# A change to a kernel

A Trainium2 kernel in raw Bass. Each change is traced through the code before it is run; then its result is given, and at the end why.

## The inputs

The reference program's inputs, by name, type and shape:

~~~text
x: float32 [1250, 512]
src: int32 [20000]
dst: int32 [20000]
L0_gnn_W: float32 [512, 512]
L0_gnn_a: float32 [1024, 1]
L0_gnn_base_w: float32 [512, 512]
L0_gnn_spline_w: float32 [512, 512, 8]
L1_gnn_W: float32 [3, 512, 512]
L1_gnn_b: float32 [3, 512]
L1_gnn_gamma: float32 [3, 512]
L1_gnn_beta: float32 [3, 512]
~~~

## The kernel

This version passes the check below. Parts that the changes do not touch are left out, as marked.

~~~python
from contextlib import ExitStack
import concourse.bass as bass
from concourse import mybir
F32 = mybir.dt.float32
F32R = mybir.dt.float32r
F16 = mybir.dt.float16
I32 = mybir.dt.int32
ALU = mybir.AluOpType
ACT = mybir.ActivationFunctionType
AX = mybir.AxisListType.X
P = 128
N = 1250
D = 512
E = 20000
LAYERS = 3
NT = -(-N // P)
NP = NT * P
DC = D // P
NG = 3
G = 418
NGP = NG * G
TAIL = N - (NT - 1) * P
LASTG = N - (NG - 1) * G
HALF = NP // 2
HB = HALF // 2
SUB = P // 2
STEPS = NP // SUB
WIN = 10
CHUNKS = 160
WINDOWS = CHUNKS // WIN
EP = CHUNKS * P
NO_NODE = 4096
ROWS = 125
ROWLEN = E // ROWS
SPL = 8
KB = SPL + 1
BLK = DC * D
INV_STEP = 2.5
LEAK = 0.2
EPS = 1e-5
PAIR = 2
UNITS = KB * DC // PAIR
SUNITS = SPL * DC // PAIR
RING = 6
EARLY = 2
AHEAD = 4
YB = 4
def build(nc, x, xT, src_c, dst_c, dst_flat, W, a, wk, gwT, gvec, outT):
    x1_dram = nc.dram_tensor("x1_scratch", (D, N), F32, kind="Internal").ap()
    with ExitStack() as ctx:
        def sem(name):
            return ctx.enter_context(nc.semaphore(name))
        base = 16512
        used = {}
        def at(name, col, shape, dt):
            size = 1
            for s in shape:
                size *= s
            size = size * (2 if dt == F16 else 4)
            used[name] = (col, col + -(-size // 4))
            return nc.alloc_sbuf_tensor_at(name, [P, *shape], dt, offset=base + 4 * col)
        Z1, Z2, Z3, Z4, Z5 = 0, 12800, 31232, 36352, 50432
        CT = at("CT", Z1, [NT, NP], F16)
# ... lines 64 to 66 left out
        XT = at("XT", Z1, [DC, NGP], F32)
        CF = at("CF", Z1, [NT, NP], F32R)
        WKf = at("WKf", Z2, [KB, BLK], F32)
        WKh = at("WKh", Z2, [KB, 2, BLK], F16)
        XH = at("XH", Z2, [DC, NP], F32R)
        XL = at("XL", Z2 + 5120, [DC, NP], F32R)
        GWf = at("GWf", Z2 + 10240, [DC, D], F32)
        GWH = at("GWH", Z2 + 12288, [DC, D], F32R)
        GWL = at("GWL", Z2 + 14336, [DC, D], F32R)
        C9 = at("C9", Z2 + 16384, [NP], F16)
        XR = at("XR", Z2, [DC, NGP], F32)
        hx = at("hx", Z3, [NT, D], F32)
        EX = at("EX", Z3, [3, NP], F32)
        EX1 = at("EX1", Z3 + 3 * NP, [NP], F32)
        AGG = at("AGG", Z3, [DC, NGP], F32)
        Z = at("Z", Z3, [DC, NGP], F32)
        hH = at("hH", Z4, [NT, D], F16)
        hL = at("hL", Z4 + 2560, [NT, D], F16)
        OS = at("OS", Z4 + 5120, [2, WIN, HALF], F16)
        AL = at("AL", Z4 + 5120, [NT, NP], F16)
        U = at("U", Z4 + 5120, [NP], F32)
        SCR = at("SCR", Z4 + 6400, [NP], F32)
        MSK = at("MSK", Z4 + 7680, [2, NP], F16)
        DG = at("DG", Z4 + 8960, [2, NT, P], F32)
        DG2 = at("DG2", Z4 + 11520, [NT, P], F32)
        OD = at("OD", Z4 + 11520, [2, P, WIN], F16)
        WAB = at("WAB", Z4 + 12800, [2, D], F32)
        PQ = at("PQ", Z4 + 11520, [2, NP], F32)
        WS = at("WS", Z4 + 11520, [2, BLK // 2], F32)
        UC = PAIR * G
        kv, ka, kb, kc01, kd = (at(f"k{n}", Z4 + i * 2 * UC, [2, UC], F32) for i, n in enumerate("vabcd"))
        kc2 = at("kc2", Z1 + DC * NGP, [UC], F32)
        kc = [kc01[:, 0, :], kc01[:, 1, :], kc2[:, :]]
        BHL = at("BHL", Z4 + 10 * UC, [RING, 2, PAIR, G], F16)
# ... lines 101 to 106 left out
        YH = at("YH", Z4, [NT, D], F32R)
        YL = at("YL", Z4 + 5120, [NT, D], F32R)
        z5 = [Z5]
        def small(name, shape, dt=F32):
            h = at(name, z5[0], shape, dt)
            z5[0] = -(-used[name][1] // 8) * 8
            return h
# ... lines 114 to 126 left out
        cen = small("cen", [SPL])
        tiny = small("tiny", [2])
        mv = small("mv", [3, NT])
# ... lines 130 to 134 left out
        wsc = small("wsc", [4])
# ... lines 136 to 141 left out
        dvb = small("dvb", [NP])
# ... lines 143 to 153 left out
        JC = at("JC", Z4 + 5120, [STEPS, CHUNKS], F32)
        JW = at("JW", Z4 + 2560, [2 * DC, D], F16)
        JH = at("JH", Z4 + 5120, [2 * NT, D], F16)
        dsti2 = at("dsti2", Z4, [CHUNKS], I32)
        rowd = at("rowd", Z4 + 160, [ROWLEN], F32)
        DVD = at("DVD", dvb_at, [NT, P], F32)
        tot = at("tot", Z4 + 320, [4, STEPS + 2], F32)
        RDN = at("RDN", Z4 + 13568, [G], F32)
        bank = ctx.enter_context(nc.psum_tensor("bank", [P, 8, 512], F32))
        LNQ = [lnq[:, :], lnq1[:, :]]
        WSR = [WS[:, 0, :], WS[:, 1, :], WS3[:, :]]
# ... lines 165 to 194 left out
        dvb_set = sem("dvb_set")
# ... lines 196 to 199 left out
        dv_spread = sem("dv_spread")
# ... lines 201 to 224 left out
        agg_out = sem("agg_out")
# ... lines 226 to 233 left out
        k_abs = sem("k_abs")
        k_clip = sem("k_clip")
        k_sq = sem("k_sq")
        k_cubea = sem("k_cubea")
        k_cubeb = sem("k_cubeb")
        k_val = sem("k_val")
        k_silu = sem("k_silu")
        k_high = sem("k_high")
        k_low = sem("k_low")
        k_used = sem("k_used")
        kan_copied = sem("kan_copied")
# ... lines 245 to 260 left out
        y_low = sem("y_low")
        z_done = sem("z_done")
        z_out = sem("z_out")
# ... lines 264 to 268 left out
        def each(ap, n):
            return bass.AP(ap.tensor, ap.offset, [ap.ap[0], [0, n], ap.ap[1]])
        def wide(ap, m):
            return bass.AP(ap.tensor, ap.offset, [ap.ap[0], ap.ap[1], [0, m]])
        block = ctx.enter_context(nc.Block())
        @block.sync
        def _(sp):
# ... lines 276 to 283 left out
            sp.dma_start(hx[:, 0:NT - 1, :], x[0:(NT - 1) * P, :].rearrange("(t p) d -> p t d", p=P)).then_inc(x_in, 16)
            sp.dma_start(hx[0:TAIL, NT - 1, :], x[(NT - 1) * P:N, :]).then_inc(x_in, 16)
            for i in range(KB):
                if i >= 1:
                    sp.wait_ge(wk_in, 16 * i)
                sp.dma_start(WKf[:, i, :].rearrange("p (c o) -> p c o", c=DC),
                             wk[i * D:(i + 1) * D, :].rearrange("(c p) o -> p c o", p=P)).then_inc(wk_in, 16)
            sp.dma_start(gpar[:, :, :, :], gvec).then_inc(gpar_in, 16)
            sp.wait_ge(agg_unit, (DC + 1) * NG)
            sp.dma_start(XT[:, :, 0:N], xT.rearrange("(c p) n -> p c n", p=P)).then_inc(xT_in, 16)
            for l in range(LAYERS):
                if l > 0:
                    sp.wait_ge(gw_low, l)
                else:
                    sp.wait_ge(k_used, (NG - 1) * UNITS + RING + PAIR * 6)
                sp.dma_start(GWf[:, :, :], gwT[l].rearrange("(c p) o -> p c o", p=P)).then_inc(gw_in, 16)
                if l == 0:
                    sp.wait_ge(kan_copied, NG + 1)
                    sp.dma_start(x1_dram.rearrange("(c p) n -> p c n", p=P), XT[:, :, 0:N]).then_inc(x1_out, 16)
            sp.wait_ge(y_done, LAYERS * NT)
            sp.wait_ge(x1_out, 16)
            sp.dma_start(XR[:, :, 0:N], x1_dram.rearrange("(c p) n -> p c n", p=P)).then_inc(xr_in, 16)
            for c in range(DC):
                sp.wait_ge(out_set, c + 1)
                sp.dma_start(outT[c * P:(c + 1) * P, :], Z[:, c, 0:N]).then_inc(stored, 16)
            sp.wait_ge(stored, 16 * DC)
        @block.gpsimd
        def _(pool):
# ... lines 312 to 323 left out
            for j in range(NT):
                pool.wait_ge(att_high, j + 1)
                nc.gpsimd.tensor_tensor(AL[:, j, :], EX[:, j % 3, :], CT[:, j, :], ALU.subtract).then_inc(att_low, 1)
            for n in range(2 * KB):
                pool.wait_ge(wk_scaled, 2 * (n // 2) + 2)
                pool.wait_ge(wk_high, n + 1)
                part = slice(n % 2 * (BLK // 2), (n % 2 + 1) * (BLK // 2))
                nc.gpsimd.tensor_tensor(WKh[:, n // 2, 1, part], WSR[n % 3], WKh[:, n // 2, 0, part], ALU.subtract
                                        ).then_inc(wk_low, 1)
            pool.wait_ge(dvc_set, 1)
            pool.wait_ge(wk_low, 2 * KB)
            nc.gpsimd.tensor_tensor(DVD[:, :, :], each(ident[:, :], NT), wide(dvc[:, :], P), ALU.mult
                                    ).then_inc(dv_diag, 1)
            pool.wait_ge(agg_unit, (DC + 1) * NG)
            nc.gpsimd.memset(XT[:, :, N:NGP], 0.0).then_inc(xpad_set, 1)
            with pool.Fori(0, NG) as g:
                for u in range(SUNITS):
                    pool.wait_ge(k_sq, g * SUNITS + (u + 1))
                    nc.gpsimd.tensor_tensor(kd[:, u % 2, :], kd[:, u % 2, :], kb[:, u % 2, :], ALU.mult
                                            ).then_inc(k_cubeb, 1)
            def split_weights(l):
                pool.wait_ge(gw_high, l + 1)
                nc.gpsimd.tensor_tensor(GWL[:, :, :], GWf[:, :, :], GWH[:, :, :].bitcast(F32), ALU.subtract
                                        ).then_inc(gw_low, 1)
            pool.wait_ge(k_used, (NG - 1) * UNITS + RING + PAIR * 8)
            split_weights(0)
            pool.wait_ge(k_used, NG * UNITS + RING)
            nc.gpsimd.memset(XH[:, :, NGP:NP].bitcast(F32), 0.0).then_inc(xpads_zero, 1)
            nc.gpsimd.memset(XL[:, :, NGP:NP].bitcast(F32), 0.0).then_inc(xpads_zero, 1)
            for t in range(NT):
                pool.wait_ge(cf_copied, t + 1)
                d = CF[:, t, t * P:(t + 1) * P]
                nc.gpsimd.tensor_tensor(d, d.bitcast(F32), ident[:, :], ALU.add).then_inc(cf_set, 1)
            for l in range(1, LAYERS):
                pool.wait_ge(y_done, NT * l)
                split_weights(l)
        @block.scalar
        def _(act):
            act.wait_ge(wa_spread, 1)
            nc.scalar.copy(WAB[:, :, :], bank[:, 4:6, :]).then_inc(wa_set, 1)
            def copy_sub(t, half, n):
                act.wait_ge(sub_counted, n + 2)
                for s in range(2):
                    src = bank[s * SUB:(s + 1) * SUB, 2 * half:2 * half + 2, 0:HB]
                    dst = CT[half * SUB:(half + 1) * SUB, t:t + 1, s * HALF:(s + 1) * HALF]
                    ins = nc.scalar.copy(dst.rearrange("p a (b c) -> p (a b) c", b=2), src)
                ins.then_inc(sub_copied, 1)
            def statistics(t):
                act.wait_ge(x_in, 32)
                act.wait_ge(wa_set, 1)
                for i in range(2):
                    nc.scalar.activation(bank[:, 4 + i, :], hx[:, t + i, :], ACT.Identity, accum_out=mv[:, 0, t + i:t + i + 1])
                act.drain()
                nc.scalar.mul(mv[:, 1, t:t + 2], mv[:, 0, t:t + 2], -1.0 / D)
                act.drain()
                for i in range(2):
                    nc.scalar.activation(bank[:, 4 + i, :], hx[:, t + i, :], ACT.Square, bias=mv[:, 1, t + i:t + i + 1],
                                         accum_out=mv[:, 2, t + i:t + i + 1])
                act.drain()
            def activations(t):
                act.wait_ge(ln_rows, 1)
                for i in (t, t + 1):
                    nc.scalar.activation(hx[:, i, :], hx[:, i, :], ACT.Relu, bias=lnr[:, 1, i:i + 1],
                                         scale=lnr[:, 0, i:i + 1]).then_inc(h_rows, 1)
                for i in (t, t + 1):
                    act.wait_ge(h_rows, i + 1)
                    nc.scalar.copy(hH[:, i, :], hx[:, i, :]).then_inc(h_high, 1)
# ... lines 391 to 428 left out
            def exponentials(j):
                if j >= 3:
                    act.wait_ge(att_low, j - 2)
                if j >= 2:
                    act.wait_ge(att_f32, j - 1)
                nc.scalar.activation(EX[:, j % 3, :], PQ[:, 0, :], ACT.Exp, bias=mx[:, 4, j:j + 1])
                nc.scalar.activation(EX2[j % 2], PQ[:, 1, :], ACT.Exp, bias=mx[:, 5, j:j + 1]).then_inc(exps, 1)
            exponentials(0)
            for j in range(NT):
                if j + 1 < NT:
                    exponentials(j + 1)
                act.wait_ge(att_f32, j + 1)
                nc.scalar.copy(CT[:, j, :], EX[:, j % 3, :]).then_inc(att_high, 1)
            act.wait_ge(wscale_set, 1)
            act.wait_ge(att_f32, NT)
            for i in range(KB):
                for n in (2 * i, 2 * i + 1):
                    if n >= 3:
                        act.wait_ge(wk_low, n - 2)
                    part = slice(n % 2 * (BLK // 2), (n % 2 + 1) * (BLK // 2))
                    nc.scalar.mul(WSR[n % 3], WKf[:, i, part], wsc[:, 0:1]).then_inc(wk_scaled, 1)
                for n in (2 * i, 2 * i + 1):
                    act.wait_ge(wk_scaled, n + 1)
                    part = slice(n % 2 * (BLK // 2), (n % 2 + 1) * (BLK // 2))
                    nc.scalar.copy(WKh[:, i, 0, part], WSR[n % 3]).then_inc(wk_high, 1)
            nc.scalar.activation(mv[:, 1, 0:1], tiny[:, 0:1], ACT.Abs)
            act.wait_ge(agg_out, NG * DC)
            with act.Fori(0, NG) as g:
                def distance(u):
                    act.wait_ge(agg_out, NG * DC)
                    src = AGG[:, PAIR * (u % 2):PAIR * (u % 2) + PAIR, bass.ds(g * G, G)]
                    nc.scalar.activation(kv[:, u % 2, :].rearrange("p (c n) -> p c n", c=PAIR), src, ACT.Abs,
                                         bias=cen[:, u // 2:u // 2 + 1], scale=INV_STEP).then_inc(k_abs, 1)
                def high(u):
                    act.wait_ge(k_used, g * UNITS + (u + 1))
                    nc.scalar.copy(BHL[:, u % RING, 0, :, :], kc[u % 3].rearrange("p (c n) -> p c n", c=PAIR)
                                   ).then_inc(k_high, 1)
                distance(0)
                for u in range(SUNITS):
                    if u + 1 < SUNITS:
                        distance(u + 1)
                    if u >= 2:
                        act.wait_ge(k_val, g * SUNITS + (u - 1))
                        high(u - 2)
                    act.wait_ge(k_clip, g * SUNITS + (u + 1))
                    act.wait_ge(k_low, g * UNITS + (u + 1))
                    nc.scalar.activation(kc[u % 3], ka[:, u % 2, :], ACT.Square, scale=(1.0 / 6.0) ** 0.5)
                    nc.scalar.activation(kd[:, u % 2, :], kb[:, u % 2, :], ACT.Square, scale=(4.0 / 6.0) ** 0.5
                                         ).then_inc(k_sq, 1)
                for u in range(SUNITS, UNITS):
                    act.wait_ge(k_low, g * UNITS + (u + 1))
                    act.wait_ge(k_val, g * SUNITS + (u - 1))
                    high(u - 2)
                    src = AGG[:, PAIR * (u % 2):PAIR * (u % 2) + PAIR, bass.ds(g * G, G)]
                    nc.scalar.activation(kc[u % 3].rearrange("p (c n) -> p c n", c=PAIR), src, ACT.Silu
                                         ).then_inc(k_silu, 1)
                for u in range(SUNITS, UNITS):
                    act.wait_ge(k_silu, g * (UNITS - SUNITS) + (u - SUNITS + 1))
                    high(u)
            def deviation(g):
                act.wait_ge(ln_var, g + 1)
                if g >= 2:
                    act.wait_ge(ln_y, g - 1)
                nc.scalar.activation(rst[:, g % 2, :], bank[:, 6 + g % 2, 0:G], ACT.Sqrt, bias=tiny[:, 1:2],
                                     scale=1.0 / D).then_inc(ln_std, 1)
            def high_part(g):
                act.wait_ge(ln_y, g + 1)
                nc.scalar.activation(XH[:, :, g * G:(g + 1) * G], AGG[:, :, g * G:(g + 1) * G], ACT.Relu
                                     ).then_inc(x_high, 1)
            def squared(g):
                act.wait_ge(ln_dev, g + 1)
                if g >= 2:
                    act.wait_ge(ln_sqadded, g - 1)
                nc.scalar.activation(sq2[:, 1 - g % 2, :, :], AGG[:, :, g * G:(g + 1) * G], ACT.Square).then_inc(ln_sqr, 1)
            nc.scalar.activation(wsc[:, 3:4], tiny[:, 0:1], ACT.Sqrt)
            act.wait_ge(dv_spread, 1)
            nc.scalar.copy(dvb[:, :], bank[:, 5:8, :].rearrange("p b c -> p (b c)")[:, 0:NP]).then_inc(dvb_set, 1)
# ... lines 506 to 508 left out
            act.wait_ge(k_used, (NG - 1) * UNITS + RING + PAIR * 7)
            nc.scalar.copy(GWH[:, :, :], GWf[:, :, :]).then_inc(gw_high, 1)
            deviation(0)
            deviation(1)
            act.wait_ge(k_used, NG * UNITS + RING)
            high_part(0)
            nc.scalar.copy(C9[:, :], C16[:, NT - 1, :]).then_inc(c9_set, 1)
            high_part(1)
            squared(2)
            deviation(2)
            def widen(t):
                act.wait_ge(c9_set, 1)
                act.wait_ge(x1_out, 16)
                act.wait_ge(ln_dev, NG)
                if t >= NT // 2:
                    act.wait_ge(cf_copied, t)
                src = C9[:, :] if t == NT - 1 else C16[:, t, :]
                nc.scalar.copy(CF[:, t, :], src).then_inc(cf_copied, 1)
            def feature_high(l, t):
                act.wait_ge(y_done, l * NT + (t + 1))
                nc.scalar.mul(YH[:, t, :], bank[:, t % YB, :], dvc[:, t:t + 1]).then_inc(y_high, 1)
# ... lines 530 to 556 left out
        def _(dve):
            V = nc.vector
            def diagonals(out, cols, done):
                n = out.shape[1]
                V.tensor_tensor(out, each(ident[:, :], n), wide(cols, P), ALU.mult).then_inc(done, 1)
            V.memset(ones[:, :], 1.0)
            V.memset(ones16[:, :], 1.0)
            V.memset(zero16[:, :], 0.0)
            V.memset(cnt[:, :], 0.0)
            for p in range(SPL):
                V.memset(cen[:, p:p + 1], 0.5 * SPL - 0.5 - p)
            V.memset(tiny[:, 0:1], 1e-30)
            V.memset(tiny[:, 1:2], EPS)
            dve.drain()
            V.memset(wsc[:, :], 0.0).then_inc(consts2_set, 1)
            for i, (free, n) in enumerate(((sub_counted, 2), (g_onehots_used, 2), (sub_copied, 2), (k_used, RING),
                                           (k_low, 3), (kan_copied, 1), (y_low, YB), (z_out, YB))):
# ... lines 574 to 627 left out
            def extract(first, step, buf, done):
                V.tensor_scalar(kwin[:, buf, :], key[:, bass.ds(first, WIN)], koff[:, bass.ds(step, 1)], None,
                                ALU.subtract)
                V.tensor_copy(swin[:, buf, :], srcm[:, bass.ds(first, WIN)]).then_inc(done, 1)
            def destination_rows(buf):
                V.tensor_tensor(OD[:, buf, :, :], iotaw[:, :, :], each(kwin[:, buf, :], P), ALU.is_equal)
            def source_rows(buf, k0, k1, ready):
                for k in range(k0, k1):
                    ins = V.tensor_scalar(OS[:, buf, k, :], iota[:, :], swin[:, buf, k:k + 1], None, ALU.is_equal)
                ins.then_inc(ready, 1)
            def row_scales():
                dve.wait_ge(ln_rowstd, 1)
                V.reciprocal(lnr[:, 0, :], lnr[:, 0, :])
                dve.drain()
                V.tensor_tensor(lnr[:, 1, :], mv[:, 1, :], lnr[:, 0, :], ALU.mult).then_inc(ln_rows, 1)
            bad = dve.value_load(ctl[0:1, STEPS:STEPS + 1], min_val=0, max_val=1 << 20)
            with dve.If(bad > 0):
                def every_window(d):
                    with dve.Fori(0, WINDOWS // 2) as w:
                        for buf in range(2):
                            n = (d * (WINDOWS // 2) + w) * 2 + buf
                            dve.wait_ge(g_onehots_used, n + 1)
                            extract(w * (2 * WIN) + buf * WIN, d, buf, g_window_set)
                            dve.wait_ge(g_window_set, n + 1)
                            destination_rows(buf)
                            source_rows(buf, 0, WIN // 2, g_onehots)
                            source_rows(buf, WIN // 2, WIN, g_onehots)
# ... lines 655 to 662 left out
                def one_window(t):
                    for half in range(2):
                        dve.wait_ge(sub_counted, t * 2 + (half + 1))
                        dve.wait_ge(window_set, t * 2 + (half + 1))
                        destination_rows(half)
                        source_rows(half, 0, WIN // 2, onehots)
                        first = dve.value_load(ctl[0:1, bass.ds(t * 2 + (half + 1), 1)], min_val=0, max_val=CHUNKS - WIN)
                        dve.drain()
                        extract(first, t * 2 + (half + 1), 1 - half, window_set)
                        source_rows(half, WIN // 2, WIN, onehots)
# ... lines 673 to 731 left out
            for g in range(NG):
# ... lines 733 to 739 left out
                for c in range(DC):
                    dve.wait_ge(agg_unit, u + 2 + c)
                    V.tensor_tensor(AGG[:, c, g * G:(g + 1) * G], bank[:, (u + 1 + c) % 8, 0:G], RDN[:, :], ALU.mult
                                    ).then_inc(agg_out, 1)
            dve.wait_ge(agg_unit, (DC + 1) * NG)
            def low(g, u):
                dve.wait_ge(k_high, g * UNITS + (u + 1))
                V.tensor_tensor(BHL[:, u % RING, 1, :, :].rearrange("p c n -> p (c n)"), kc[u % 3],
                                BHL[:, u % RING, 0, :, :].rearrange("p c n -> p (c n)"), ALU.subtract).then_inc(k_low, 1)
            def turn(g, u):
                v = (u - 1) % 2
                if u < SUNITS:
                    dve.wait_ge(k_abs, g * SUNITS + (u + 1))
                    V.tensor_scalar(ka[:, u % 2, :], kv[:, u % 2, :], 2.0, 2.0, ALU.min, ALU.subtract)
                    V.tensor_scalar(kb[:, u % 2, :], kv[:, u % 2, :], 1.0, 1.0, ALU.min, ALU.subtract
                                    ).then_inc(k_clip, 1)
                if u >= 1:
                    dve.wait_ge(k_sq, g * SUNITS + u)
                    V.tensor_tensor(kc[(u - 1) % 3], kc[(u - 1) % 3], ka[:, v, :], ALU.mult).then_inc(k_cubea, 1)
                if u >= 2:
                    low(g, u - 2)
                if u >= 1:
                    dve.wait_ge(k_cubea, g * SUNITS + u)
                    dve.wait_ge(k_cubeb, g * SUNITS + u)
                    V.tensor_tensor(kc[(u - 1) % 3], kd[:, v, :], kc[(u - 1) % 3], ALU.subtract).then_inc(k_val, 1)
            def copied(g):
                dve.wait_ge(k_used, g * UNITS + (UNITS + RING))
                dve.wait_ge(xT_in, 16)
                dve.wait_ge(xpad_set, 1)
                for c in range(DC):
                    xc = XT[:, c, bass.ds(g * G, G)]
                    ins = V.scalar_tensor_tensor(xc, bank[:, c, 0:G], wsc[:, 1:2], xc, ALU.mult, ALU.add)
                ins.then_inc(kan_copied, 1)
            def group(g, last):
                for u in range(AHEAD, SUNITS + 1):
                    turn(g, u)
                for u in range(SUNITS - 1, UNITS):
                    low(g, u)
                if not last:
                    for u in range(AHEAD):
                        turn(g + 1, u)
                if not last:
                    copied(g)
            for u in range(AHEAD):
                turn(0, u)
            with dve.Fori(0, NG - 1) as g:
                group(g, False)
            group(NG - 1, True)
            def chunk_sum(out, src, done):
                V.tensor_tensor(out, src[:, 0, :], src[:, 1, :], ALU.add)
                V.tensor_tensor(lnp[:, :], src[:, 2, :], src[:, 3, :], ALU.add)
                dve.drain()
                V.tensor_tensor(out, out, lnp[:, :], ALU.add).then_inc(done, 1)
                dve.drain()
            def added(g):
                if g >= 2:
                    dve.wait_ge(ln_sum, g - 1)
                chunk_sum(lnx[:, g % 2, :], XT[:, :, g * G:(g + 1) * G], ln_added)
            def centered(g):
                dve.wait_ge(ln_sum, g + 1)
                for c in range(DC):
                    ins = V.scalar_tensor_tensor(AGG[:, c, g * G:(g + 1) * G], bank[:, 4 + g % 2, 0:G], -1.0 / D,
                                                 XT[:, c, g * G:(g + 1) * G], ALU.mult, ALU.add)
                ins.then_inc(ln_dev, 1)
            def squares_added(g):
                dve.wait_ge(ln_sqr, g + 1)
                if g >= 2:
                    dve.wait_ge(ln_var, g - 1)
                chunk_sum(LNQ[g % 2], sq2[:, 1 - g % 2, :, :], ln_sqadded)
            def inverse(g):
                dve.wait_ge(ln_std, g + 1)
                V.reciprocal(rst[:, g % 2, :], rst[:, g % 2, :]).then_inc(ln_inv, 1)
            def normalized(g):
                dve.wait_ge(ln_inv, g + 1)
                for c in range(DC):
                    y = AGG[:, c, g * G:(g + 1) * G]
                    ins = V.tensor_tensor(y, y, rst[:, g % 2, :], ALU.mult)
                ins.then_inc(ln_y, 1)
            def split_low(g):
                dve.wait_ge(x_high, g + 1)
                y = slice(g * G, (g + 1) * G)
                V.scalar_tensor_tensor(XL[:, :, y], AGG[:, :, y], 0.0, XH[:, :, y].bitcast(F32), ALU.max, ALU.subtract
                                       ).then_inc(x_low, 1)
            def feature_low(l, t):
                dve.wait_ge(y_high, l * NT + (t + 1))
                V.scalar_tensor_tensor(YL[:, t, :], bank[:, t % YB, :], dvc[:, t:t + 1], YH[:, t, :].bitcast(F32),
                                       ALU.mult, ALU.subtract).then_inc(y_low, 1)
# ... lines 827 to 850 left out
            def finish(l, c, last):
                if last:
                    dve.wait_ge(xr_in, 16)
                    dve.wait_ge(relu_set, l * DC + (c + 1))
                    V.tensor_tensor(Z[:, c, 0:N], Z[:, c, 0:N], XR[:, c, 0:N], ALU.add).then_inc(out_set, 1)
                else:
                    dve.wait_ge(x_high, l * DC + (NG + c + 1))
                    V.tensor_tensor(XL[:, c, 0:NGP], Z[:, c, :], XH[:, c, 0:NGP].bitcast(F32), ALU.subtract
                                    ).then_inc(x_low, 1)
# ... lines 860 to 890 left out
        def _(pe):
# ... lines 892 to 895 left out
            def spread(b0, dg, n, done=None):
                for i in range(n):
                    ins = mm(bank[:, b0 + i // 4, (i % 4) * P:(i % 4 + 1) * P], ones[:, :], dg[:, i, :],
                             start=True, stop=True)
                if done is not None:
                    ins.then_inc(done, 1)
# ... lines 902 to 904 left out
            def count(half, buf, n, ready, used, start, stop):
                for k in range(WIN):
                    if k % (WIN // 2) == 0:
                        pe.wait_ge(ready, n * 2 + (k // (WIN // 2) + 1))
                    for b in range(2):
                        ins = mm(bank[:, 2 * half + b, 0:HB], OD[:, buf, :, k], OS[:, buf, k, b * HB:(b + 1) * HB],
                                 start=(start and k == 0), stop=(stop and k == WIN - 1))
                return ins.then_inc(used, 1)
# ... lines 913 to 960 left out
            def attend(g, k, j):
                cols = slice(g * G, (g + 1) * G)
                if k == 0:
                    parts = [(ones16[:, :], CT), (ones16[:, :], AL)]
                else:
                    fh, fl = (h[:, j, (k - 1) * P:k * P] for h in (hH, hL))
                    parts = [(fh, CT), (fh, AL), (fl, CT)]
                for i, (lhs, m) in enumerate(parts):
                    ins = mm(bank[:, ((DC + 1) * g + k) % 8, 0:G], lhs, m[:, j, cols],
                             start=(j == 0 and i == 0), stop=(j == NT - 1 and i == len(parts) - 1))
                if j == NT - 1:
                    ins.then_inc(agg_unit, 1)
# ... lines 973 to 990 left out
            def means(g):
                pe.wait_ge(ln_added, g + 1)
                if g >= 2:
                    pe.wait_ge(ln_dev, g - 1)
                mm(bank[:, 4 + g % 2, 0:G], ones[:, :], lnx[:, g % 2, :], start=True, stop=True).then_inc(ln_sum, 1)
            def variances(g):
                pe.wait_ge(ln_sqadded, g + 1)
                if g >= 2:
                    pe.wait_ge(ln_std, g - 1)
                mm(bank[:, 6 + g % 2, 0:G], ones[:, :], LNQ[g % 2], start=True, stop=True).then_inc(ln_var, 1)
            def units(g, last):
                for u in range(UNITS):
                    pe.wait_ge(k_low, g * UNITS + (u + 4))
                    if u == 0:
                        pe.wait_ge(kan_copied, g + 1)
                    for o in range(DC):
                        for q in range(PAIR):
                            wcol = (PAIR * (u % 2) + q) * D + o * P
                            wh, wl = (WKh[:, u // 2, i, wcol:wcol + P] for i in range(2))
                            bh, bl = (BHL[:, u % RING, i, q, :] for i in range(2))
                            for i, (lhs, rhs) in enumerate(((wh, bh), (wh, bl), (wl, bh))):
                                ins = mm(bank[:, o, 0:G], lhs, rhs, start=(u == 0 and q == 0 and i == 0),
                                         stop=(u == UNITS - 1 and q == PAIR - 1 and i == 2))
                    ins.then_inc(k_used, 1)
                    if last and u == UNITS - 5:
                        pe.wait_ge(dvb_set, 1)
                        means(0)
                        means(1)
                    if last and u == UNITS - 3:
                        variances(0)
                        variances(1)
            with pe.Fori(0, NG - 1) as g:
                units(g, False)
            units(NG - 1, True)
            means(2)
            pe.wait_ge(xpads_zero, 2)
            pe.wait_ge(kan_copied, NG + 1)
            def feature(t, c):
                xh, xl = (X[:, c, t * P:(t + 1) * P] for X in (XH, XL))
                for i, (lhs, rhs) in enumerate(((xh, GWH), (xh, GWL), (xl, GWH))):
                    ins = mm(bank[:, t % YB, :], lhs, rhs[:, c, :], start=(c == 0 and i == 0),
                             stop=(c == DC - 1 and i == 2))
                if c == DC - 1:
                    ins.then_inc(y_done, 1)
            def layer(l, first):
                pe.wait_ge(gw_low, l + 1)
# ... lines 1037 to 1066 left out
_ORDER = ["x", "xT", "src_c", "dst_c", "dst_flat", "W", "a", "wk", "gwT", "gvec"]
def kernel(**inputs):
# ... lines 1069 to 1072 left out
    src = np.pad(i["src"], (0, EP - E))
# ... lines 1074 to 1089 left out
    aps = [nc.dram_tensor(f"in_{k}", arrays[k].shape, mybir.dt.from_np(arrays[k].dtype), kind="ExternalInput").ap()
           for k in _ORDER]
    out = nc.dram_tensor("outT", (D, N), F32, kind="ExternalOutput").ap()
# ... lines 1093 to 1096 left out
~~~

## The check

Each version is built for the chip and then run in the instruction-level simulator with its race detector on. The run must end, and the outputs must be finite and agree with the reference within bounds. A version can fail by a data race, a semaphore race, a deadlock, NaN or inf, wrong values, a read of memory that it has not written, or a refusal by the build. The simulator fills memory that was never written with NaN and refuses most reads of bytes that still belong to an earlier tile.

## Change 1, to the kernel above

~~~diff
--- before.py
+++ after.py
@@ -40,10 +40,11 @@
 EPS = 1e-5
 PAIR = 2
 UNITS = KB * DC // PAIR
-SUNITS = SPL * DC // PAIR
+HALVES = DC // PAIR
+TWINS = SPL // 2
+TURNS = TWINS * HALVES
 RING = 6
 EARLY = 2
-AHEAD = 4
 YB = 4
 def build(nc, x, xT, src_c, dst_c, dst_flat, W, a, wk, gwT, gvec, outT):
     x1_dram = nc.dram_tensor("x1_scratch", (D, N), F32, kind="Internal").ap()
@@ -72,8 +73,8 @@
         XL = at("XL", Z2 + 5120, [DC, NP], F32R)
         GWf = at("GWf", Z2 + 10240, [DC, D], F32)
         GWH = at("GWH", Z2 + 12288, [DC, D], F32R)
-        GWL = at("GWL", Z2 + 14336, [DC, D], F32R)
-        C9 = at("C9", Z2 + 16384, [NP], F16)
+        GWL = at("GWL", Z2 + 16384, [DC, D], F32R)
+        C9 = at("C9", Z2 + 14336, [NP], F16)
         XR = at("XR", Z2, [DC, NGP], F32)
         hx = at("hx", Z3, [NT, D], F32)
         EX = at("EX", Z3, [3, NP], F32)
@@ -94,10 +95,11 @@
         PQ = at("PQ", Z4 + 11520, [2, NP], F32)
         WS = at("WS", Z4 + 11520, [2, BLK // 2], F32)
         UC = PAIR * G
-        kv, ka, kb, kc01, kd = (at(f"k{n}", Z4 + i * 2 * UC, [2, UC], F32) for i, n in enumerate("vabcd"))
-        kc2 = at("kc2", Z1 + DC * NGP, [UC], F32)
-        kc = [kc01[:, 0, :], kc01[:, 1, :], kc2[:, :]]
-        BHL = at("BHL", Z4 + 10 * UC, [RING, 2, PAIR, G], F16)
+        kx = at("kx", Z4, [9, UC], F32)
+        kr, ka, ks, kb = kx[:, 0:3, :], kx[:, 3:5, :], kx[:, 5:7, :], kx[:, 7:9, :]
+        kh = [at("kh0", Z4 + 7528, [2, UC], F16)[:, :, :], at("kh1", Z1 + DC * NGP, [2, UC], F16)[:, :, :]]
+        km = at("km", Z1 + DC * NGP + 840, [UC], F16)
+        BHL = at("BHL", Z4 + 8368, [RING, 2, PAIR, G], F16)
         sq2 = at("sq2", Z4, [2, DC, G], F32)
         lnx = at("lnx", Z4 + 2 * DC * G, [2, G], F32)
         lnp = at("lnp", Z4 + 2 * DC * G + 840, [G], F32)
@@ -231,11 +233,14 @@
         wk_scaled = sem("wk_scaled")
         wk_high = sem("wk_high")
         wk_low = sem("wk_low")
-        k_abs = sem("k_abs")
+        k_far = sem("k_far")
+        k_near = sem("k_near")
         k_clip = sem("k_clip")
         k_sq = sem("k_sq")
-        k_cubea = sem("k_cubea")
-        k_cubeb = sem("k_cubeb")
+        k_cube = sem("k_cube")
+        k_mask = sem("k_mask")
+        k_upper = sem("k_upper")
+        k_lower = sem("k_lower")
         k_val = sem("k_val")
         k_silu = sem("k_silu")
         k_high = sem("k_high")
@@ -295,7 +300,7 @@
                 if l > 0:
                     sp.wait_ge(gw_low, l)
                 else:
-                    sp.wait_ge(k_used, (NG - 1) * UNITS + RING + PAIR * 6)
+                    sp.wait_ge(k_used, (NG - 1) * UNITS + RING + HALVES + 2 * 2 * HALVES)
                 sp.dma_start(GWf[:, :, :], gwT[l].rearrange("(c p) o -> p c o", p=P)).then_inc(gw_in, 16)
                 if l == 0:
                     sp.wait_ge(kan_copied, NG + 1)
@@ -336,16 +341,10 @@
                                     ).then_inc(dv_diag, 1)
             pool.wait_ge(agg_unit, (DC + 1) * NG)
             nc.gpsimd.memset(XT[:, :, N:NGP], 0.0).then_inc(xpad_set, 1)
-            with pool.Fori(0, NG) as g:
-                for u in range(SUNITS):
-                    pool.wait_ge(k_sq, g * SUNITS + (u + 1))
-                    nc.gpsimd.tensor_tensor(kd[:, u % 2, :], kd[:, u % 2, :], kb[:, u % 2, :], ALU.mult
-                                            ).then_inc(k_cubeb, 1)
             def split_weights(l):
                 pool.wait_ge(gw_high, l + 1)
                 nc.gpsimd.tensor_tensor(GWL[:, :, :], GWf[:, :, :], GWH[:, :, :].bitcast(F32), ALU.subtract
                                         ).then_inc(gw_low, 1)
-            pool.wait_ge(k_used, (NG - 1) * UNITS + RING + PAIR * 8)
             split_weights(0)
             pool.wait_ge(k_used, NG * UNITS + RING)
             nc.gpsimd.memset(XH[:, :, NGP:NP].bitcast(F32), 0.0).then_inc(xpads_zero, 1)
@@ -451,40 +450,78 @@
                     act.wait_ge(wk_scaled, n + 1)
                     part = slice(n % 2 * (BLK // 2), (n % 2 + 1) * (BLK // 2))
                     nc.scalar.copy(WKh[:, i, 0, part], WSR[n % 3]).then_inc(wk_high, 1)
-            nc.scalar.activation(mv[:, 1, 0:1], tiny[:, 0:1], ACT.Abs)
+            nc.scalar.activation(mv[:, 1, 0:1], tiny[:, 0:1], ACT.Silu)
+            act.wait_ge(dv_spread, 1)
+            nc.scalar.copy(dvb[:, :], bank[:, 5:8, :].rearrange("p b c -> p (b c)")[:, 0:NP]).then_inc(dvb_set, 1)
+            def agg_half(g, h):
+                return AGG[:, PAIR * h:PAIR * h + PAIR, g * G:(g + 1) * G]
+            def as_half(ap):
+                return ap.rearrange("p (c n) -> p c n", c=PAIR)
+            def middle(n):
+                g, j, h = n // TURNS, n % TURNS // HALVES, n % HALVES
+                if n >= 3:
+                    act.wait_ge(k_cube, n - 2)
+                nc.scalar.activation(as_half(kr[:, n % 3, :]), agg_half(g, h), ACT.Abs, bias=cen[:, j:j + 1],
+                                     scale=INV_STEP).then_inc(k_far, 1)
+            def nearest(n):
+                act.wait_ge(k_far, n + 1)
+                nc.scalar.activation(kr[:, n % 3, :], kr[:, n % 3, :], ACT.Abs, bias=cen[:, 4:5]).then_inc(k_near, 1)
+            def clipped(n):
+                act.wait_ge(k_near, n + 1)
+                if n >= 2:
+                    act.wait_ge(k_cube, n - 1)
+                nc.scalar.activation(ka[:, n % 2, :], kr[:, n % 3, :], ACT.Relu, bias=cen[:, 5:6], scale=-1.0)
+                nc.scalar.activation(kr[:, n % 3, :], kr[:, n % 3, :], ACT.Relu, bias=cen[:, 6:7], scale=-1.0
+                                     ).then_inc(k_clip, 1)
+            def squares_of(n, i):
+                act.wait_ge(k_clip, n + 1)
+                if i >= 2:
+                    act.wait_ge(k_low, i - 1)
+                nc.scalar.activation(ks[:, i % 2, :], ka[:, n % 2, :], ACT.Square, scale=(1.0 / 6.0) ** 0.5)
+                if n >= 2:
+                    act.wait_ge(k_val, n - 1)
+                nc.scalar.activation(kb[:, n % 2, :], kr[:, n % 3, :], ACT.Square, scale=(4.0 / 6.0) ** 0.5
+                                     ).then_inc(k_sq, 1)
+            def silu_of(g, h, i):
+                if i >= 2:
+                    act.wait_ge(k_low, i - 1)
+                nc.scalar.activation(as_half(ks[:, i % 2, :]), agg_half(g, h), ACT.Silu).then_inc(k_silu, 1)
+            def high(i):
+                g, m = divmod(i, HALVES + TURNS)
+                if m < HALVES:
+                    act.wait_ge(k_silu, g * HALVES + m + 1)
+                    act.wait_ge(k_used, g * UNITS + m + 1)
+                    nc.scalar.copy(BHL[:, m % RING, 0, :, :], as_half(ks[:, i % 2, :])).then_inc(k_high, 1)
+                else:
+                    n = g * TURNS + m - HALVES
+                    act.wait_ge(k_val, n + 1)
+                    if n >= 2:
+                        act.wait_ge(k_lower, n - 1)
+                    nc.scalar.copy(kh[n % 2][:, 0, :], ks[:, i % 2, :]).then_inc(k_high, 1)
             act.wait_ge(agg_out, NG * DC)
-            with act.Fori(0, NG) as g:
-                def distance(u):
-                    act.wait_ge(agg_out, NG * DC)
-                    src = AGG[:, PAIR * (u % 2):PAIR * (u % 2) + PAIR, bass.ds(g * G, G)]
-                    nc.scalar.activation(kv[:, u % 2, :].rearrange("p (c n) -> p c n", c=PAIR), src, ACT.Abs,
-                                         bias=cen[:, u // 2:u // 2 + 1], scale=INV_STEP).then_inc(k_abs, 1)
-                def high(u):
-                    act.wait_ge(k_used, g * UNITS + (u + 1))
-                    nc.scalar.copy(BHL[:, u % RING, 0, :, :], kc[u % 3].rearrange("p (c n) -> p c n", c=PAIR)
-                                   ).then_inc(k_high, 1)
-                distance(0)
-                for u in range(SUNITS):
-                    if u + 1 < SUNITS:
-                        distance(u + 1)
-                    if u >= 2:
-                        act.wait_ge(k_val, g * SUNITS + (u - 1))
-                        high(u - 2)
-                    act.wait_ge(k_clip, g * SUNITS + (u + 1))
-                    act.wait_ge(k_low, g * UNITS + (u + 1))
-                    nc.scalar.activation(kc[u % 3], ka[:, u % 2, :], ACT.Square, scale=(1.0 / 6.0) ** 0.5)
-                    nc.scalar.activation(kd[:, u % 2, :], kb[:, u % 2, :], ACT.Square, scale=(4.0 / 6.0) ** 0.5
-                                         ).then_inc(k_sq, 1)
-                for u in range(SUNITS, UNITS):
-                    act.wait_ge(k_low, g * UNITS + (u + 1))
-                    act.wait_ge(k_val, g * SUNITS + (u - 1))
-                    high(u - 2)
-                    src = AGG[:, PAIR * (u % 2):PAIR * (u % 2) + PAIR, bass.ds(g * G, G)]
-                    nc.scalar.activation(kc[u % 3].rearrange("p (c n) -> p c n", c=PAIR), src, ACT.Silu
-                                         ).then_inc(k_silu, 1)
-                for u in range(SUNITS, UNITS):
-                    act.wait_ge(k_silu, g * (UNITS - SUNITS) + (u - SUNITS + 1))
-                    high(u)
+            for g in range(NG):
+                for h in range(HALVES):
+                    i = g * (HALVES + TURNS) + h
+                    silu_of(g, h, i)
+                    if g == 0:
+                        middle(h)
+                    if i >= 1:
+                        high(i - 1)
+                    if g == 0:
+                        nearest(h)
+                if g == 0:
+                    clipped(0)
+                for t in range(TURNS):
+                    n, i = g * TURNS + t, g * (HALVES + TURNS) + HALVES + t
+                    squares_of(n, i)
+                    if n + 1 < NG * TURNS:
+                        clipped(n + 1)
+                    if n + 2 < NG * TURNS:
+                        middle(n + 2)
+                    high(i - 1)
+                    if n + 2 < NG * TURNS:
+                        nearest(n + 2)
+            high(NG * (HALVES + TURNS) - 1)
             def deviation(g):
                 act.wait_ge(ln_var, g + 1)
                 if g >= 2:
@@ -501,12 +538,10 @@
                     act.wait_ge(ln_sqadded, g - 1)
                 nc.scalar.activation(sq2[:, 1 - g % 2, :, :], AGG[:, :, g * G:(g + 1) * G], ACT.Square).then_inc(ln_sqr, 1)
             nc.scalar.activation(wsc[:, 3:4], tiny[:, 0:1], ACT.Sqrt)
-            act.wait_ge(dv_spread, 1)
-            nc.scalar.copy(dvb[:, :], bank[:, 5:8, :].rearrange("p b c -> p (b c)")[:, 0:NP]).then_inc(dvb_set, 1)
             squared(0)
             squared(1)
             act.wait_ge(gw_in, 16)
-            act.wait_ge(k_used, (NG - 1) * UNITS + RING + PAIR * 7)
+            act.wait_ge(k_used, (NG - 1) * UNITS + RING + HALVES + 3 * 2 * HALVES)
             nc.scalar.copy(GWH[:, :, :], GWf[:, :, :]).then_inc(gw_high, 1)
             deviation(0)
             deviation(1)
@@ -563,14 +598,14 @@
             V.memset(ones16[:, :], 1.0)
             V.memset(zero16[:, :], 0.0)
             V.memset(cnt[:, :], 0.0)
-            for p in range(SPL):
-                V.memset(cen[:, p:p + 1], 0.5 * SPL - 0.5 - p)
+            for k, v in enumerate([1.5 - j for j in range(TWINS)] + [-2.0, 2.0, 1.0]):
+                V.memset(cen[:, k:k + 1], v)
             V.memset(tiny[:, 0:1], 1e-30)
             V.memset(tiny[:, 1:2], EPS)
             dve.drain()
             V.memset(wsc[:, :], 0.0).then_inc(consts2_set, 1)
             for i, (free, n) in enumerate(((sub_counted, 2), (g_onehots_used, 2), (sub_copied, 2), (k_used, RING),
-                                           (k_low, 3), (kan_copied, 1), (y_low, YB), (z_out, YB))):
+                                           (kan_copied, 1), (y_low, YB), (z_out, YB))):
                 V.memset(junk[:, i:i + 1], 0.0).then_inc(free, n)
             dve.wait_ge(edges_in, 48)
             V.tensor_copy(dstf[:, :], dsti[:, :])
@@ -742,49 +777,81 @@
                     V.tensor_tensor(AGG[:, c, g * G:(g + 1) * G], bank[:, (u + 1 + c) % 8, 0:G], RDN[:, :], ALU.mult
                                     ).then_inc(agg_out, 1)
             dve.wait_ge(agg_unit, (DC + 1) * NG)
-            def low(g, u):
-                dve.wait_ge(k_high, g * UNITS + (u + 1))
-                V.tensor_tensor(BHL[:, u % RING, 1, :, :].rearrange("p c n -> p (c n)"), kc[u % 3],
-                                BHL[:, u % RING, 0, :, :].rearrange("p c n -> p (c n)"), ALU.subtract).then_inc(k_low, 1)
-            def turn(g, u):
-                v = (u - 1) % 2
-                if u < SUNITS:
-                    dve.wait_ge(k_abs, g * SUNITS + (u + 1))
-                    V.tensor_scalar(ka[:, u % 2, :], kv[:, u % 2, :], 2.0, 2.0, ALU.min, ALU.subtract)
-                    V.tensor_scalar(kb[:, u % 2, :], kv[:, u % 2, :], 1.0, 1.0, ALU.min, ALU.subtract
-                                    ).then_inc(k_clip, 1)
-                if u >= 1:
-                    dve.wait_ge(k_sq, g * SUNITS + u)
-                    V.tensor_tensor(kc[(u - 1) % 3], kc[(u - 1) % 3], ka[:, v, :], ALU.mult).then_inc(k_cubea, 1)
-                if u >= 2:
-                    low(g, u - 2)
-                if u >= 1:
-                    dve.wait_ge(k_cubea, g * SUNITS + u)
-                    dve.wait_ge(k_cubeb, g * SUNITS + u)
-                    V.tensor_tensor(kc[(u - 1) % 3], kd[:, v, :], kc[(u - 1) % 3], ALU.subtract).then_inc(k_val, 1)
+            def flat(ap):
+                return ap.rearrange("p c n -> p (c n)")
+            def cube_outer(n, i):
+                dve.wait_ge(k_sq, n + 1)
+                V.tensor_tensor(ks[:, i % 2, :], ka[:, n % 2, :], ks[:, i % 2, :], ALU.mult)
+            def cube_inner(n):
+                V.tensor_tensor(kb[:, n % 2, :], kr[:, n % 3, :], kb[:, n % 2, :], ALU.mult).then_inc(k_cube, 1)
+            def spline(n, i):
+                dve.wait_ge(k_cube, n + 1)
+                V.tensor_tensor(ks[:, i % 2, :], ks[:, i % 2, :], kb[:, n % 2, :], ALU.subtract).then_inc(k_val, 1)
+            def above(n):
+                g, j, h = n // TURNS, n % TURNS // HALVES, n % HALVES
+                V.tensor_scalar(km[:, :].rearrange("p (c n) -> p c n", c=PAIR),
+                                AGG[:, PAIR * h:PAIR * h + PAIR, g * G:(g + 1) * G], (j - 1.5) / INV_STEP, None,
+                                ALU.is_ge).then_inc(k_mask, 1)
+            def low(i):
+                m = i % (HALVES + TURNS)
+                dve.wait_ge(k_high, i + 1)
+                if m < HALVES:
+                    V.tensor_tensor(flat(BHL[:, m % RING, 1, :, :]), ks[:, i % 2, :], flat(BHL[:, m % RING, 0, :, :]),
+                                    ALU.subtract).then_inc(k_low, 1)
+                else:
+                    n = i // (HALVES + TURNS) * TURNS + m - HALVES
+                    V.tensor_tensor(kh[n % 2][:, 1, :], ks[:, i % 2, :], kh[n % 2][:, 0, :], ALU.subtract
+                                    ).then_inc(k_low, 1)
+            def both(u):
+                return BHL[:, u % RING, :, :, :].rearrange("p i c n -> p i (c n)")
+            def upper(n, i):
+                u = n // TURNS * UNITS + HALVES + 2 * (n % TURNS)
+                dve.wait_ge(k_low, i + 1)
+                dve.wait_ge(k_mask, n + 1)
+                dve.wait_ge(k_used, u + 1)
+                mask = bass.AP(km[:, :].tensor, km[:, :].offset, [km[:, :].ap[0], [0, 2], km[:, :].ap[1]])
+                V.tensor_tensor(both(u), kh[n % 2], mask, ALU.mult).then_inc(k_upper, 1)
+            def lower(n):
+                u = n // TURNS * UNITS + HALVES + 2 * (n % TURNS)
+                dve.wait_ge(k_upper, n + 1)
+                dve.wait_ge(k_used, u + 2)
+                V.tensor_tensor(both(u + 1), kh[n % 2], both(u), ALU.subtract).then_inc(k_lower, 1)
             def copied(g):
                 dve.wait_ge(k_used, g * UNITS + (UNITS + RING))
                 dve.wait_ge(xT_in, 16)
                 dve.wait_ge(xpad_set, 1)
                 for c in range(DC):
-                    xc = XT[:, c, bass.ds(g * G, G)]
-                    ins = V.scalar_tensor_tensor(xc, bank[:, c, 0:G], wsc[:, 1:2], xc, ALU.mult, ALU.add)
+                    xc = XT[:, c, g * G:(g + 1) * G]
+                    ins = V.scalar_tensor_tensor(xc, bank[:, 4 * (g % 2) + c, 0:G], wsc[:, 1:2], xc, ALU.mult, ALU.add)
                 ins.then_inc(kan_copied, 1)
-            def group(g, last):
-                for u in range(AHEAD, SUNITS + 1):
-                    turn(g, u)
-                for u in range(SUNITS - 1, UNITS):
-                    low(g, u)
-                if not last:
-                    for u in range(AHEAD):
-                        turn(g + 1, u)
-                if not last:
-                    copied(g)
-            for u in range(AHEAD):
-                turn(0, u)
-            with dve.Fori(0, NG - 1) as g:
-                group(g, False)
-            group(NG - 1, True)
+            for g in range(NG):
+                for h in range(HALVES):
+                    i = g * (HALVES + TURNS) + h
+                    if h == 0 and g >= 1:
+                        above(g * TURNS - 1)
+                        low(i - 1)
+                        upper(g * TURNS - 1, i - 1)
+                        lower(g * TURNS - 1)
+                    elif h >= 1:
+                        low(i - 1)
+                for t in range(TURNS):
+                    n, i = g * TURNS + t, g * (HALVES + TURNS) + HALVES + t
+                    if t == TURNS // 2 and g >= 1:
+                        copied(g - 1)
+                    cube_outer(n, i)
+                    if t >= 1:
+                        above(n - 1)
+                    low(i - 1)
+                    cube_inner(n)
+                    if t >= 1:
+                        upper(n - 1, i - 1)
+                    spline(n, i)
+                    if t >= 1:
+                        lower(n - 1)
+            above(NG * TURNS - 1)
+            low(NG * (HALVES + TURNS) - 1)
+            upper(NG * TURNS - 1, NG * (HALVES + TURNS) - 1)
+            lower(NG * TURNS - 1)
             def chunk_sum(out, src, done):
                 V.tensor_tensor(out, src[:, 0, :], src[:, 1, :], ALU.add)
                 V.tensor_tensor(lnp[:, :], src[:, 2, :], src[:, 3, :], ALU.add)
@@ -998,30 +1065,38 @@
                 if g >= 2:
                     pe.wait_ge(ln_std, g - 1)
                 mm(bank[:, 6 + g % 2, 0:G], ones[:, :], LNQ[g % 2], start=True, stop=True).then_inc(ln_var, 1)
-            def units(g, last):
-                for u in range(UNITS):
-                    pe.wait_ge(k_low, g * UNITS + (u + 4))
-                    if u == 0:
-                        pe.wait_ge(kan_copied, g + 1)
-                    for o in range(DC):
-                        for q in range(PAIR):
-                            wcol = (PAIR * (u % 2) + q) * D + o * P
-                            wh, wl = (WKh[:, u // 2, i, wcol:wcol + P] for i in range(2))
-                            bh, bl = (BHL[:, u % RING, i, q, :] for i in range(2))
-                            for i, (lhs, rhs) in enumerate(((wh, bh), (wh, bl), (wl, bh))):
-                                ins = mm(bank[:, o, 0:G], lhs, rhs, start=(u == 0 and q == 0 and i == 0),
-                                         stop=(u == UNITS - 1 and q == PAIR - 1 and i == 2))
-                    ins.then_inc(k_used, 1)
-                    if last and u == UNITS - 5:
-                        pe.wait_ge(dvb_set, 1)
+            def unit(g, u, p, h):
+                for o in range(DC):
+                    for q in range(PAIR):
+                        wcol = (PAIR * h + q) * D + o * P
+                        wh, wl = (WKh[:, p, i, wcol:wcol + P] for i in range(2))
+                        bh, bl = (BHL[:, u % RING, i, q, :] for i in range(2))
+                        for i, (lhs, rhs) in enumerate(((wh, bh), (wh, bl), (wl, bh))):
+                            ins = mm(bank[:, 4 * (g % 2) + o, 0:G], lhs, rhs, start=(u == 0 and q == 0 and i == 0),
+                                     stop=(u == UNITS - 1 and q == PAIR - 1 and i == 2))
+                ins.then_inc(k_used, 1)
+            for g in range(NG):
+                last = g == NG - 1
+                if g == 1:
+                    pe.wait_ge(dvb_set, 1)
+                if g >= 2:
+                    pe.wait_ge(kan_copied, g)
+                for h in range(HALVES):
+                    pe.wait_ge(k_low, g * (HALVES + TURNS) + h + 1)
+                    unit(g, h, SPL, h)
+                for t in range(TURNS):
+                    j, h = divmod(t, HALVES)
+                    u = HALVES + 2 * t
+                    pe.wait_ge(k_upper, g * TURNS + t + 1)
+                    unit(g, u, j + TWINS, h)
+                    pe.wait_ge(k_lower, g * TURNS + t + 1)
+                    unit(g, u + 1, j, h)
+                    if last and t == TURNS - 3:
                         means(0)
                         means(1)
-                    if last and u == UNITS - 3:
+                    if last and t == TURNS - 2:
                         variances(0)
                         variances(1)
-            with pe.Fori(0, NG - 1) as g:
-                units(g, False)
-            units(NG - 1, True)
             means(2)
             pe.wait_ge(xpads_zero, 2)
             pe.wait_ge(kan_copied, NG + 1)
~~~

### Trace

1. Hunks in order.
- Constants: SUNITS and AHEAD go; HALVES=2, TWINS=4, TURNS=8 come; UNITS stays 18.
- GWL moves to Z2+16384, C9 to Z2+14336.
- kv/ka/kb/kc/kd become kx (kr 3 slots, ka, ks, kb 2 each), kh0, kh1, km; BHL shifts to Z4+8368.
- Semaphores k_far, k_near, k_cube, k_mask, k_upper, k_lower replace k_abs, k_cubea, k_cubeb.
- SP's GWf wait, Pool's cube loop and Pool's k_used wait change.
- ACT: dvb copy moves before an unrolled loop; GWH wait changes.
- DVE: cen values, no k_low seed, new turn functions, copied on banks 4*(g%2)+c.
- PE: unit order silu, then planes j+4 and j; banks alternate.

2. Space. UC=836. kr is Z4+0..2508, ka 2508..4180, ks 4180..5852, kb 5852..7524, kh0 7528..8364, BHL 8368..13384. RDN begins at 13568, so nothing printed collides. In Z1, XT ends at 5016, kh1 is 5016..5852, km 5856..6274. C16's address is left out; CF rows are 1280 columns and `if t >= NT // 2: act.wait_ge(cf_copied, t)` fits a C16 from 6400, above km. Lines 104 to 106, likely the other layer-norm buffers, are unseen.

3. Do GWf, GWH, GWL and C9 overwrite live weights? A WKh plane takes 2048 columns: GWf is plane 5, GWH plane 6, C9 plane 7, GWL plane 8. In the last group units 0,1 use plane 8; 2..5 planes 4/0; 6..9 planes 5/1; 10..13 planes 6/2; 14..17 planes 7/3. SP waits 36+6+10=52, that is 46 PE increments beyond the seed of 6: ten units, plane 5 finished. ACT waits 56: fourteen units, plane 6 finished. Pool lost its k_used wait, but `pool.wait_ge(gw_high, l + 1)` follows that 56, and plane 8 ended at unit 1. C9 is written after `k_used >= NG*UNITS+RING`. All four hold.

4. Is the arithmetic the same? Old plane p used |2.5x+3.5-p|. Planes j and j+4 have centres at 2.5x = j-3.5 and j+0.5, with midpoint j-1.5. cen[j]=1.5-j gives the distance to the midpoint; a second Abs with bias -2 gives the distance r to the nearer centre. ka=relu(2-r), kr=relu(1-r), ks=ka³/6, kb=(4/6)kr³, and spline subtracts them. The two supports have half-width 2 and centres 4 apart, so they meet only at zero. The mask `(j - 1.5) / INV_STEP` with is_ge picks plane j+4, and PE uses `unit(g, u, j + TWINS, h)` on the upper result, then j on the lower. Multiplying f16 parts by 0 or 1 and subtracting is exact. cen[7] is unwritten but never read.

5. Buffer reuse. kr: middle(3) waits k_cube 1, hence cube_inner(0) is done. ka: clipped(2) waits k_cube 1, incremented after cube_outer(0). ks: squares_of(n,i) waits k_low i-1, so low(i-2) is done; for i=2 that is low(0). kb: squares_of(2) waits k_val 1, spline(0). kh: high for n=2 waits k_lower 1, lower(0). km: above(n) overwrites after upper(n-1), on the same strict-FIFO queue, and lower(n-1) had waited for k_upper.

6. Same-engine read after write, which the Trainium skill's "VectorE: DVE Perf Modes" calls unsafe without a semaphore. spline reads ks and kb after `k_cube, n + 1`, on the instruction behind cube_outer. upper waits k_mask and k_low; lower waits k_upper; low waits k_high, which ACT raises after k_val. On ACT, nearest waits k_far, clipped waits k_near, squares_of waits k_clip, high waits k_silu or k_val. No gap appears.

7. First trips for deadlock. ACT: silu 0, middle 0, nearest 0, silu 1, middle 1, high(0) (k_used 6>=1), nearest 1, clipped(0). squares_of(0,2) waits k_low 1; DVE's low(0) needs k_high 1, present. DVE cube_outer(0) takes k_sq 1; low(1) needs k_high 2. ACT reaches high(1) through clipped(1) and middle(2), neither waiting on DVE. Then cube_inner(0), spline(0). At t=1, squares_of(1,3) needs k_low 2, clipped(2) and middle(3) need k_cube 1, high(2) needs k_val 1. DVE upper(0) needs k_low 3, k_used 3; lower(0) k_used 4. All met.

8. Group boundary. At g=1, silu i=10 waits k_low 9, given by low(8) in DVE's t=7. high(9) needs k_val 8 and k_lower 6; lower(6) ends t=7. DVE's above(7), low(9), upper(7), lower(7) follow. silu 11 needs k_low 10; high(10) needs k_used 19, thirteen PE units, all fed by then. squares_of(8,12) needs k_low 11, given by low(10) at h=1. It proceeds.

9. Could means(0) inside PE's last group block? It sits after fourteen units of that group, count 56, and needs ln_added, which follows DVE's lower(23). That one has U=53 and its wait is `k_used >= u + 2` with u=52, so 54. 56 covers it. copied(1) at t=4 needs 42, already there. variances(0) follows unit 15; ACT's squared comes after high(29) and ln_dev, without more PE units. No cycle.

10. BHL slots: 18%6=0, so local and global indices agree. Writing unit U needs k_used U+1, meaning unit U-6 finished. high covers the silu halves, upper and lower the rest.

11. Banks. Group 0 uses 0..3, group 1 uses 4..7, group 2 uses 0..3. PE waits dvb_set before group 1, and kan_copied>=2 before group 2: seed 1 plus copied(0). copied(0) reads 0..3 during group 1; copied(1) reads 4..7 during group 2 and precedes added(0), so means and variances find 4..7 free. The final copied call is left out; for g=2 it selects banks 0..3, while means(2) writes bank 4.

12. Moved dvb copy: might `act.wait_ge(dv_spread, 1)` never pass? Pool issues DVD before its KAN work, needing dvc_set and wk_low 18, both of which the old cube loop also needed first. PE's spread call is in left-out lines, but the printed PE code from means on contains none, so it precedes the units. This wait also replaces the removed Pool ordering: WS at Z4+11520..13568 overlaps BHL slots 3 to 5, and dv_spread comes after wk_low 18, before DVE's first k_high.

13. First writes over hH, hL, AL and CT: ACT waits agg_out, DVE waits agg_unit 15. At the end, lnx (3344..4180) and lnp (4184..4602) cover ka and ks; the last ACT reads there are behind k_sq and k_high waits of DVE. sq2 over kr is written after ln_dev.

14. Operands: Pool touches no PSUM; the f16 outputs are in SBUF; the mask's zero step is on a read. k_low lost its seed of 3, and PE now waits h+1, matching low(0), low(1).

15. Weighing: no fault was found. The riskiest new accesses are DVE's BHL writes over the old WS bytes, ordered by `act.wait_ge(dv_spread, 1)`, and the alternating banks, closed by `pe.wait_ge(kan_copied, g)`. Remaining doubt lies in the left-out PE spread and layer-norm addresses. The forecast is a pass.

Verdict before the run: it passes the check (chance of passing: 86 in 100).

### Result

The version passed the check. It also gave the right result on a Trainium2 chip.

## Why change 1 passed

A near version failed with a semaphore race:

~~~text
SemaphoreRace: DVE (I-2094) increments semaphore 175:k_val from 10 to 11 and is not ordered after Activation (I-868)'s wait for it >= 10, which can be met by Activation (I-866) (incremented it to 10) and also by this update: on hardware the wait may pass after either.
~~~

From that version to this one:

~~~diff
--- before.py
+++ after.py
@@ -243,4 +243,5 @@
         k_lower = sem("k_lower")
         k_val = sem("k_val")
+        k_silu = sem("k_silu")
         k_high = sem("k_high")
         k_low = sem("k_low")
@@ -479,5 +480,5 @@
                 nc.scalar.activation(ks[:, i % 2, :], ka[:, n % 2, :], ACT.Square, scale=(1.0 / 6.0) ** 0.5)
                 if n >= 2:
-                    act.wait_ge(k_val, i - 1)
+                    act.wait_ge(k_val, n - 1)
                 nc.scalar.activation(kb[:, n % 2, :], kr[:, n % 3, :], ACT.Square, scale=(4.0 / 6.0) ** 0.5
                                      ).then_inc(k_sq, 1)
@@ -485,13 +486,14 @@
                 if i >= 2:
                     act.wait_ge(k_low, i - 1)
-                nc.scalar.activation(as_half(ks[:, i % 2, :]), agg_half(g, h), ACT.Silu).then_inc(k_val, 1)
+                nc.scalar.activation(as_half(ks[:, i % 2, :]), agg_half(g, h), ACT.Silu).then_inc(k_silu, 1)
             def high(i):
                 g, m = divmod(i, HALVES + TURNS)
-                act.wait_ge(k_val, i + 1)
                 if m < HALVES:
+                    act.wait_ge(k_silu, g * HALVES + m + 1)
                     act.wait_ge(k_used, g * UNITS + m + 1)
                     nc.scalar.copy(BHL[:, m % RING, 0, :, :], as_half(ks[:, i % 2, :])).then_inc(k_high, 1)
                 else:
                     n = g * TURNS + m - HALVES
+                    act.wait_ge(k_val, n + 1)
                     if n >= 2:
                         act.wait_ge(k_lower, n - 1)
~~~

The easiest place to break is the group boundary, where ACT starts the next silu before DVE has finished the last spline. At g=1, `silu_of` with i=10 waits only for k_low 9, which `low(8)` gives; DVE issues `spline(7)` after that. ACT then runs `high(9)`, which copies the ks slot that `spline(7)` writes. `act.wait_ge(k_val, n + 1)` with n=7 asks for 8, and only DVE's splines increment k_val. Silu completions go to k_silu.

In the near version both kinds incremented k_val, and `high` waited for `i + 1`, which is 10 here. Before these two, k_val stands at 9: two silus and seven splines. ACT's silu can make it 10 while `spline(7)` is still pending. The message shows that order: Activation (I-866), likely that silu, reaches 10; Activation (I-868), likely `high(9)`, waits for 10; DVE (I-2094), likely `spline(7)`, goes from 10 to 11. The copy could then read ks before the subtraction, so harm on a chip is likely (not run). The rule, that a wait must not be satisfiable by an increment that it does not count, comes from the message; the early silu comes from the code.

The trace in hindsight. No single step decided the pass. Steps 5 to 8 closed reuse, same-engine reads and progress, but none asked which engines increment each semaphore, the question on which the near version failed. Step 8 came closest: it placed silu 10 after `low(8)` and gave `high(9)` its k_val 8.

Step 8 is false where it ties "k_lower 6" to "lower(6) ends t=7": value 6 is given by `lower(5)`, in t=6; `lower(6)` gives 7. The wait is still met.

Step 2 is also too broad in "nothing printed collides": WS and PQ, both printed, share columns with BHL, and it is order in time that keeps them apart, as step 12 shows for WS.

Step 2 guessed C16's start at 6400 and left lines 104 to 106 open; step 12 inferred the place of PE's unseen spread call. The simulator pass settles both doubts for the checker, and the chip run gave the right result.

To carry over. When a software pipeline is unrolled so that one engine may start the next group's work early, list for each semaphore every engine that increments it. Check that a wait's count cannot be reached by the early engine's increment in place of the producer's.
